# A change to a kernel

A Trainium2 kernel in raw Bass. Each change is traced through the code before it is run; then its result is given, and at the end why.

## The inputs

From the reference program:

~~~python
kernel_name = 'mk_gnn_resnorm_d4_gnn_r8_2a2450'
~~~

The reference program's inputs, by name, type and shape:

~~~text
x: float32 [3750, 128]
src: int32 [123750]
dst: int32 [123750]
edge_attr_10: float32 [123750, 10]
edge_attr_4: float32 [123750, 4]
edge_type_32: int32 [123750]
edge_weight: float32 [123750]
edge_weight1: float32 [123750, 1]
node_vec1: float32 [3750, 1]
L0_gnn_basis1: float32 [8, 128, 128]
L0_gnn_coeff1: float32 [32, 8]
L0_gnn_bias1: float32 [128]
L0_gnn_basis2: float32 [8, 128, 128]
L0_gnn_coeff2: float32 [32, 8]
L0_gnn_bias2: float32 [128]
L1_gnn_weight: float32 [128, 128]
L1_gnn_bias: float32 [128]
L2_gnn_W1: float32 [128, 128]
L2_gnn_as1: float32 [8, 16]
L2_gnn_ad1: float32 [8, 16]
L2_gnn_b1: float32 [128]
L2_gnn_W2: float32 [128, 128]
L2_gnn_as2: float32 [8, 16]
L2_gnn_ad2: float32 [8, 16]
L2_gnn_b2: float32 [128]
L3_gnn_W_sc0: float32 [32, 32]
L3_gnn_W_sc1: float32 [32, 32]
L3_gnn_W_l10: float32 [32, 32]
L3_gnn_W_l11: float32 [32, 32]
L3_gnn_W_l20: float32 [64, 32]
L3_gnn_W_l21: float32 [64, 32]
L3_gnn_W_fc1: float32 [10, 100]
L3_gnn_W_fc2: float32 [100, 128]
~~~

## The kernel

This version passes the check below. Parts that the changes do not touch are left out, as marked.

~~~python
from contextlib import ExitStack, contextmanager
import math
import concourse.bass as bass
from concourse import mybir
F32 = mybir.dt.float32
BF16 = mybir.dt.bfloat16
F16 = mybir.dt.float16
I32 = mybir.dt.int32
ALU = mybir.AluOpType
ACT = mybir.ActivationFunctionType
AX_X = mybir.AxisListType.X
DVE_ENGINE = mybir.EngineType.DVE
P = 128
N, E, D = 3750, 123750, 128
REL, BASES = 32, 8
HEADS, CH = 8, 16
# ... lines 17 to 37 left out
UNIT = 3
# ... lines 39 to 50 left out
BANKS = 6
# ... lines 52 to 82 left out
    def sb(name, shape, dt):
        return ctx.enter_context(nc.sbuf_tensor(f"{tag}_{name}", shape, dt))
# ... lines 85 to 93 left out
    env.ident = env.keep("ident", [P, P], F32)
    env.ident_bf = env.keep("ident_bf", [P, P], BF16)
    env.iota_bf = env.keep("iota_bf", [P, P], BF16)
    env.iota_row = env.keep("iota_row", [P, P], F32)
    env.above = env.keep("above", [P, P], F32)
    env.below = env.keep("below", [P, P], F32)
    env.ones = env.keep("ones", [P, P], F32)
    env.tile_mask = env.keep("tile_mask", [P, SLOT_BUFS], F32)
    env.head_mask = env.keep("head_mask", [P, HEADS], F32)
    env.head_sel = env.keep("head_sel", [P, HEADS], F32)
    env.head_sel_t = env.keep("head_sel_t", [HEADS, P], F32)
    env.head_rows = env.keep("head_rows", [P, P], F32)
    env.tile_sel = env.keep("tile_sel", [P, SLOT_BUFS], F32)
    env.other_tile = env.keep("other_tile", [P, SLOT_BUFS], F32)
    env.first_idx = env.keep("first_idx", [P, FIRSTS], I32)
    env.x = env.keep("x", [P, BLKS + 1, D], F32)
    env.stats = env.keep("stats", [P, BLKS, 6], F32)
    env.mean = env.keep("mean", [P, BLKS], F32)
    env.spread = env.keep("spread", [P, BLKS], F32)
    env.rstd = env.keep("rstd", [P, BLKS], F32)
    env.shift = env.keep("shift", [P, BLKS], F32)
    env.eps = env.keep("eps", [P, 1], F32)
# ... lines 116 to 119 left out
        sb, ps = stage_memory(nc, ctx, "setup")
# ... lines 121 to 186 left out
def sort_edges(env, inp, dst, records, relation_layers, weights_dram, table):
    nc = env.nc
    with ExitStack() as ctx:
        sb, ps = stage_memory(nc, ctx, "sort")
# ... lines 191 to 203 left out
        place_edges(env, records, lo_rows, weights_dram, table, parts)
def one_hots(dve, to, values, digits):
    wide = values.rearrange("p (q i) -> p q i", i=4).unsqueeze(2).to_broadcast(list(to.shape))
    return dve.tensor_tensor(to, wide, digits.unsqueeze(1).to_broadcast(list(to.shape)), ALU.is_equal)
def count_edges(env, inp, dst, records, layers, lo_rows, parts):
# ... lines 209 to 218 left out
    with ExitStack() as ctx:
        sb, ps = stage_memory(nc, ctx, "count")
        ints = {n: sb(f"{n}_i", [P, EC], I32) for n in ("src", "typ")}
        floats = {n: sb(f"{n}_in", [P, EC], F32) for n in ("w", "w1")}
# ... lines 223 to 252 left out
        def _(sp):
# ... lines 254 to 275 left out
            load_lanes(sp, floats["w1"], inp["edge_weight1"].rearrange("e o -> (e o)"), s["loaded"])
# ... lines 277 to 297 left out
        def _(dve):
# ... lines 299 to 301 left out
            for name in ("w", "w1"):
# ... lines 303 to 363 left out
        def _(act):
# ... lines 365 to 375 left out
            act.copy(recs[:, :, R_W1], floats["w1"][:, :])
# ... lines 377 to 397 left out
def place_edges(env, records, lo_rows, weights_dram, table, parts):
# ... lines 399 to 408 left out
    with ExitStack() as ctx:
        sb, ps = stage_memory(nc, ctx, "place")
# ... lines 411 to 440 left out
        table_rows = table.rearrange("(n h r) f -> n h (r f)", h=2, r=REL // 2)
# ... lines 442 to 485 left out
        def _(dve):
            def find_hots(b):
                j = b % 2
                now = slice(b * SB, (b + 1) * SB)
                wide = lo_wide[:, b % lo_bufs, :, :]
# ... lines 491 to 493 left out
                dve.tensor_tensor(hot_lo_t[:, j, :, :], wide, lane.unsqueeze(2).to_broadcast([P, SB, P]), ALU.is_equal)
                for k in range(SB):
                    op = dve.scalar_tensor_tensor(earlier[:, j, k, :], wide[:, k, :], lo_f32[:, b * SB + k:b * SB + k + 1], above,
# ... lines 497 to 646 left out
    env.rel_bias = keep("rel_bias", [P, 1])
    env.gcn_w = keep("gcn_w", [P, D])
    env.gcn_bias = keep("gcn_bias", [P, D])
    env.gat_w = [keep(f"gat_w{k}", [P, TABLE_WIDTH]) for k in range(2)]
    env.gat_bias1 = keep("gat_bias1", [P, 1])
    env.gat_bias2 = keep("gat_bias2", [P, D])
    env.attr = keep("attr", [P, BLKS])
    env.wy = keep("wy", [P, D])
    env.w_out = keep("w_out", [P, 4, D])
    env.fc1 = keep("fc1", [8 * LEN, 8, HID])
    env.w2 = keep("w2", [HID, D + 2 * MUL])
class ReloadAndPrepare(Beside):
    WEIGHTS_AT, X_AT, X_STEP = 140, 90, 4
    def __init__(self, env, inp, records, weights_dram, weights, acc):
        self.env, self.inp, self.records, self.weights_dram, self.weights, self.acc = env, inp, records, weights_dram, weights, acc
    def memory(self, sb, ps):
        env = self.env
# ... lines 664 to 679 left out
        env, inp, s = self.env, self.inp, self.s
# ... lines 681 to 720 left out
    def act(self, act):
        env, s = self.env, self.s
        def weigh(c):
            own = slice(c * PIECE, (c + 1) * PIECE)
            act.wait_ge(self.got[c % 3], 16 * (c // 3 + 1))
            act.copy(env.w1[:, own], self.rec[:, c % 3, :, R_W1])
# ... lines 727 to 754 left out
        env, s = self.env, self.s
# ... lines 756 to 782 left out
    def take(self, dve, c):
        env, s, rec = self.env, self.s, self.rec[:, c % 3, :, :]
        own = slice(c * PIECE, (c + 1) * PIECE)
        dve.wait_ge(self.got[c % 3], 16 * (c // 3 + 1))
        dve.tensor_copy(env.tab_idx[:, own], rec[:, :, R_TAB]).then_inc(s["indexed"], 1)
# ... lines 788 to 793 left out
    def clear(self, dve, acc):
        env, s = self.env, self.s
# ... lines 796 to 804 left out
        for t, fill in ((env.src_idx, 0), (env.tab_idx, 0), (env.dst_rel, 200.0), (env.w, 0.0), (env.w1, 0.0), (env.start, 0.0)):
# ... lines 806 to 808 left out
        env, s = self.env, self.s
# ... lines 810 to 833 left out
def second_table(env, weights, table, hidden, bias, hidden_rows, bases):
# ... lines 835 to 837 left out
    with ExitStack() as ctx:
        sb, ps = stage_memory(nc, ctx, "table2")
# ... lines 840 to 850 left out
        rows = table.rearrange("(n r) f -> n (r f)", r=REL)
# ... lines 852 to 930 left out
def gather_rows(pool, env, table, idx, bufs, landed, free, free_at, count=TILES):
    depth = bufs.shape[1]
    for t in range(count):
        if t >= depth:
            pool.wait_ge(free, free_at(t - depth + 1))
        pool.indirect_dma_start(bufs[:, t % depth, :], None, table,
# ... lines 937 to 950 left out
class ByBases(Beside):
# ... lines 952 to 955 left out
        self.env, self.basis_in, self.coeff_in = env, inp["L0_gnn_basis2"], inp["L0_gnn_coeff2"]
# ... lines 957 to 992 left out
    def clear(self, dve, acc):
        dve.memset(self.coeff[:, :], 0.0).then_inc(self.s["zeroed"], 1)
        dve.tensor_scalar(self.kind_i[:, :], self.env.tab_idx[:, self.FIRST:self.tiles[-1] + 1:self.STEP], REL - 1, None,
# ... lines 996 to 1008 left out
        return q if rest == 0 and 0 <= q < self.QUADS else None
    def pe_at(self, pe, t):
        s = self.s
        n, q = self.turned_at(t, self.TURN), self.quad_at(t, self.KIND)
        if n is not None:
            pe.wait_ge(s["kept"], self.turn_no["rows", n])
            pe.transpose(self.turn_ps[:, 0:P], self.stash(n), self.env.ident[:, :]).then_inc(s["turned"], 1)
        if q is not None:
            pe.wait_ge(s["kinds_made"], q + 1)
            pe.wait_ge(s["kept"], self.turn_no["kinds", q])
            pe.transpose(self.turn_ps[:, P:2 * P], self.kinds[:, :], self.env.ident[:, :]).then_inc(s["turned"], 1)
        q = self.quad_at(t, self.MIX)
        if q is not None:
            if q == 0:
                pe.wait_ge(s["loaded"], 16 * 5)
            pe.wait_ge(s["kept"], self.turn_no["mix", q])
            pe.matmul(self.turn_ps[:, 2 * P:2 * P + 4 * BASES], self.kinds_t[:, :], self.coeff[:, :], start=True,
                      stop=True).then_inc(s["turned"], 1)
        n = self.turned_at(t, self.MULTIPLY)
        if n is not None:
            pe.wait_ge(s["kept"], self.turn_no["rows", n] + 1)
            pe.wait_ge(s["weighed_dve"], n)
            pe.wait_ge(s["weighed_act"], n)
            for j in range(2):
                mm = pe.matmul(self.made_ps[j][:, :], self.rows_t[:, :], self.basis[:, 4 * j:4 * j + 4, :].rearrange("d b f -> d (b f)"),
                               start=True, stop=True)
            mm.then_inc(s["made"], 1)
    def dve_at(self, dve, t):
        s = self.s
        q, n = self.quad_at(t, self.KIND_MADE), self.turned_at(t, self.WEIGH)
        if q is not None:
            dve.tensor_tensor(self.kinds[:, :].rearrange("p (k r) -> p k r", r=REL), over_columns(self.kind[:, 4 * q:4 * q + 4], REL),
                              over_rows(self.env.iota_row[:, 0:REL], 4), ALU.is_equal).then_inc(s["kinds_made"], 1)
        if n is not None:
            dve.wait_ge(s["kept"], self.turn_no["mix", n // 4] + 1)
            dve.wait_ge(s["made"], n + 1)
            for b in range(2):
                dve.tensor_scalar(self.halves[:, b, :], self.made_by(b), self.share_of(n, b), None, ALU.mult)
            dve.drain()
            for b in range(2):
                last = dve.scalar_tensor_tensor(self.parts[:, b, :], self.made_by(2 + b), self.share_of(n, 2 + b), self.halves[:, b, :],
                                                ALU.mult, ALU.add)
            last.then_inc(s["weighed_dve"], 1)
    def act(self, act):
        s, multiplied = self.s, self.env.sig("sum_multiplied")
        for t in range(USED):
            n, q = self.turned_at(t, self.TURN), self.quad_at(t, self.KIND)
            if n is not None:
                act.wait_ge(s["turned"], self.turn_no["rows", n] + 1)
                act.copy(self.rows_t[:, :], self.turn_ps[:, 0:P]).then_inc(s["kept"], 1)
            if q is not None:
                act.wait_ge(s["turned"], self.turn_no["kinds", q] + 1)
                act.copy(self.kinds_t[:, :], self.turn_ps[:, P:2 * P]).then_inc(s["kept"], 1)
            q = self.quad_at(t, self.MIX)
            if q is not None:
                act.wait_ge(s["turned"], self.turn_no["mix", q] + 1)
                act.copy(self.share[:, q % 2, :], self.turn_ps[:, 2 * P:2 * P + 4 * BASES]).then_inc(s["kept"], 1)
            n = self.turned_at(t, self.MULTIPLY)
            if n is not None:
                act.wait_ge(s["kept"], self.turn_no["mix", n // 4] + 1)
                act.wait_ge(s["made"], n + 1)
                if n:
                    act.wait_ge(multiplied.sem, multiplied.at(self.tiles[n - 1] + 1))
                for b in range(4, BASES):
                    last = act.activation(self.parts[:, b - 2, :], self.made_by(b), ACT.Identity, scale=self.share_of(n, b))
                last.then_inc(s["weighed_act"], 1)
    def parts_of(self, pe, t):
        n = self.tiles.index(t)
        pe.wait_ge(self.s["weighed_dve"], n + 1)
        pe.wait_ge(self.s["weighed_act"], n + 1)
        return [self.parts[:, k, :] for k in range(self.PARTS)]
def sum_over_slots(env, tag, idx, table, weight, acc, degree=False, beside=None, banks=BANKS, stream=0, bases=None):
    nc = env.nc
    parts = 2 if degree else 1
    depth = 6
    beside = beside or Beside()
    with ExitStack() as ctx:
        sb, ps = stage_memory(nc, ctx, tag)
        rows = sb("rows", [P, depth, D], F32)
        hot = sb("hot", [P, HOTS, P], F32)
# ... lines 1089 to 1095 stand in the diff
        s = {n: v.sem for n, v in sig.items()}
        v = {n: v.at for n, v in sig.items()}
        beside.memory(sb, ps)
        digits = beside.digits(ps)
        early = bases.tiles if bases else ()
        def gathered(t):
            return len([u for u in range(t % depth, t + 1, depth) if u not in early])
        block = ctx.enter_context(nc.Block(no_gpsimd_drain=True))
        @block.sync
        def _(sp):
            beside.sync(sp)
        @block.gpsimd
        def _(pool):
            for t in range(USED):
                beside.pool_at(pool, t)
                if t in early:
                    continue
                if t >= depth:
                    pool.wait_ge(s["multiplied"], v["multiplied"](t - depth + 1))
                pool.indirect_dma_start(rows[:, t % depth, :], None, table, bass.IndirectOffsetOnAxis(ap=idx[:, t:t + 1], axis=0)
                                        ).then_inc(landed[t % depth].sem, 16)
        @block.scalar
        def _(act):
            beside.act(act)
        @block.vector
        def _(dve):
            def build(t):
                dve.tensor_scalar(hot[:, t % HOTS, :], digits, env.dst_rel[:, t:t + 1], weight[:, t:t + 1],
                                  ALU.is_equal, ALU.mult).then_inc(s["hot_ready"], 1)
            dve.tensor_copy(digits, env.iota_row[:, :])
            beside.clear(dve, acc)
            if degree:
# ... lines 1128 to 1134 stand in the diff
            for t in range(USED):
                at = t + LEAD
                if t == 0 or at % SLOT_BUFS == 0:
                    starts = window_starts(env, at // SLOT_BUFS)
                if t + HOTS - 1 < USED:
                    build(t + HOTS - 1)
                dve.wait_ge(s["multiplied"], v["multiplied"](t + 1))
                dve.wait_ge(s["added"], v["added"](t + banks))
                window = acc[:, :, bass.ds(starts[at % SLOT_BUFS], P)]
                dve.tensor_tensor(window, window, sums[t % banks][:, 0:parts * P].rearrange("p (a n) -> p a n", a=parts),
                                  ALU.add).then_inc(s["added"], 1)
                beside.dve_at(dve, t)
        @block.tensor
        def _(pe):
            beside.pe_first(pe)
            for t in range(USED):
                beside.pe_at(pe, t)
                bank = sums[t % banks]
                if t in early:
                    tile_rows = bases.parts_of(pe, t)
                else:
                    pe.wait_ge(landed[t % depth].sem, landed[t % depth].at(16 * gathered(t)))
                    tile_rows = [rows[:, t % depth, :]]
                pe.wait_ge(s["hot_ready"], v["hot_ready"](t + 1))
                pe.wait_ge(s["added"], v["added"](t + 1))
                if degree:
                    pe.matmul(bank[0:1, P:2 * P], env.ones[:, 0:1], hot[:, t % HOTS, :], start=True, stop=True)
# ... lines 1162 to 1169 stand in the diff
            landed[k].passed(16 * len([t for t in range(k, USED, depth) if t not in early]))
def unit_blocks(u):
    return range(u * UNIT, (u + 1) * UNIT)
def find_spread(dve, env, own):
    (even_mean, even_m2), (odd_mean, odd_m2) = ((env.stats[:, own, k + 1], env.stats[:, own, k + 2]) for k in (0, 3))
    dve.tensor_tensor(env.spread[:, own], even_mean, odd_mean, ALU.subtract)
    dve.tensor_tensor(env.mean[:, own], even_mean, odd_mean, ALU.add)
    dve.tensor_tensor(env.rstd[:, own], even_m2, odd_m2, ALU.add)
    dve.drain()
    dve.scalar_tensor_tensor(env.spread[:, own], env.spread[:, own], 0.25, env.spread[:, own], ALU.mult, ALU.mult)
    dve.drain()
    return dve.scalar_tensor_tensor(env.rstd[:, own], env.rstd[:, own], 1.0 / D, env.spread[:, own], ALU.mult, ALU.add)
def find_shift(dve, env, own):
    dve.reciprocal(env.rstd[:, own], env.rstd[:, own])
    dve.drain()
    return dve.scalar_tensor_tensor(env.shift[:, own], env.mean[:, own], -0.5, env.rstd[:, own], ALU.mult, ALU.mult)
class Finish:
    updates = True
    def memory(self, sb, ps, spare):
        pass
    def pe_first(self, pe):
        pass
    def dve_first(self, dve):
        pass
    def act_first(self, act):
        pass
    def produce(self, pe, to, blk):
        pass
    def update(self, dve, u, made):
        pass
def finish_layer(env, tag, how, table, weights=None, width=None, scale=None):
    nc = env.nc
    with ExitStack() as ctx:
        sb, ps = stage_memory(nc, ctx, tag)
        made = [ps(f"made{j}", [P, 512], F32) for j in range(4)]
        turn = [ps(f"turn{j}", [P, 512], F32) for j in range(2)]
        out = [ps(f"out{j}", [P, 512], F32) for j in range(2)]
        x_t = sb("x_t", [P, 2, UNIT * P], F32)
        rows = sb("rows", [P, BLKS, width], F32) if weights is not None else None
        how.memory(sb, ps, out[1])
        s = {n: env.sig(f"{tag}_{n}").sem for n in (
            "made", "freed", "measured", "rooted", "shifted", "normed", "normed_last", "turned", "kept", "applied", "taken", "taken_dve", "stored")}
        block = ctx.enter_context(nc.Block(no_gpsimd_drain=True))
        freed = s["freed" if how.updates else "normed"]
        taken_by_dve = [u for u in range(UNITS) if u >= UNITS - 2 or (scale is not None and u % 2)]
        taken_by_act = [u for u in range(UNITS) if u not in taken_by_dve]
        def pair_blocks(g):
            return slice(2 * g * UNIT, 2 * (g + 1) * UNIT)
        def before_norm(u, k, b):
            return env.x[:, b, :] if how.updates else made[u % 4][:, k * P:(k + 1) * P]
        def out_rows(u):
            return rows[:, u * UNIT:(u + 1) * UNIT, :], out[u % 2][:, 0:UNIT * width].rearrange("p (b f) -> p b f", b=UNIT)
        def wait_taken(eng, u):
            if u in taken_by_dve:
                eng.wait_ge(s["taken_dve"], taken_by_dve.index(u) + 1)
            else:
                eng.wait_ge(s["taken"], taken_by_act.index(u) + 1)
        @block.tensor
        def _(pe):
            def make(u):
                if u >= 4:
                    pe.wait_ge(freed, u - 3)
                for k, b in enumerate(unit_blocks(u)):
                    mm = how.produce(pe, made[u % 4][:, k * P:(k + 1) * P], b)
                mm.then_inc(s["made"], 1)
            def turn_x(u):
                if u == UNITS - 1:
                    pe.wait_ge(s["normed_last"], 1)
                else:
                    pe.wait_ge(s["normed"], u + 1)
                for k, b in enumerate(unit_blocks(u)):
                    mm = pe.transpose(turn[u % 2][:, k * P:(k + 1) * P], env.x[:, b, :], env.ident[:, :])
                mm.then_inc(s["turned"], 1)
            def apply(u):
                pe.wait_ge(s["kept"], u + 1)
                if u >= 2:
                    wait_taken(pe, u - 2)
                for k in range(UNIT):
                    mm = pe.matmul(out[u % 2][:, k * width:(k + 1) * width], x_t[:, u % 2, k * P:(k + 1) * P],
                                   weights[:, 0:width], start=True, stop=True)
# ... lines 1250 to 1296 left out
                find_shift(dve, env, pair_blocks(g)).then_inc(s["shifted"], 1)
                if weights is not None and 2 * g - 3 in taken_by_dve:
                    take(2 * g - 3)
            u = UNITS - 1
            dve.wait_ge(s["shifted"], PAIRS)
            for k, b in enumerate(unit_blocks(u)):
                last = dve.tensor_scalar(env.x[:, b, :], before_norm(u, k, b), env.rstd[:, b:b + 1], env.shift[:, b:b + 1],
                                         ALU.mult, ALU.add)
            last.then_inc(s["normed_last"], 1)
            if weights is not None:
                for u in taken_by_dve:
                    if u > UNITS - 4:
                        take(u)
        @block.scalar
        def _(act):
            def norm(u):
                act.wait_ge(s["shifted"], u // 2 + 1)
                for k, b in enumerate(unit_blocks(u)):
                    last = act.activation(env.x[:, b, :], before_norm(u, k, b), ACT.Identity, bias=env.shift[:, b:b + 1],
                                          scale=env.rstd[:, b:b + 1])
                last.then_inc(s["normed"], 1)
            def keep(u):
                act.wait_ge(s["turned"], u + 1)
                if u >= 2:
                    act.wait_ge(s["applied"], u - 1)
                act.copy(x_t[:, u % 2, :], turn[u % 2][:, 0:UNIT * P]).then_inc(s["kept"], 1)
            def root(g):
                act.wait_ge(s["measured"], g + 1)
                own = pair_blocks(g)
                act.activation(env.rstd[:, own], env.rstd[:, own], ACT.Sqrt, bias=env.eps[:, 0:1]).then_inc(s["rooted"], 1)
            def take(u):
                act.wait_ge(s["applied"], u + 1)
                to, frm = out_rows(u)
                if scale is None:
                    act.copy(to, frm).then_inc(s["taken"], 1)
                    return
                for k, b in enumerate(unit_blocks(u)):
                    last = act.activation(to[:, k, :], frm[:, k, :], ACT.Identity, scale=scale[:, b:b + 1])
                last.then_inc(s["taken"], 1)
            how.act_first(act)
            root(0)
            for u in range(UNITS + 1):
                if u % 2 and u // 2 + 1 < PAIRS:
                    root(u // 2 + 1)
                if u < UNITS - 1:
                    norm(u)
                if weights is not None:
                    if u:
                        keep(u - 1)
                    if u >= 2 and u - 2 not in taken_by_dve:
                        take(u - 2)
        @block.sync
        def _(sp):
            count = 0
            for g in range(PAIRS):
                last = g == PAIRS - 1
                for part in ((2 * g,), (2 * g + 1,)) if last else ((2 * g, 2 * g + 1),):
                    own, u = slice(part[0] * UNIT, (part[-1] + 1) * UNIT), part[-1]
                    if weights is None:
                        if u == UNITS - 1:
                            sp.wait_ge(s["normed_last"], 1)
                        else:
                            sp.wait_ge(s["normed"], u + 1)
                        frm = env.x
                    else:
                        for v in part:
                            wait_taken(sp, v)
                        frm = rows
                    sp.dma_start(table.rearrange("(b p) f -> p b f", p=P)[:, own, :], frm[:, own, :]).then_inc(s["stored"], 16)
                    count += 1
            sp.wait_ge(s["stored"], 16 * count)
class RelationalEnd(Finish):
    updates = False
    def __init__(self, env, acc):
        self.env, self.acc = env, acc
    def produce(self, pe, to, blk):
        return pe.transpose(to, self.acc[:, 0, blk * P:(blk + 1) * P], self.env.ident[:, :])
def relational_layer(env, inp, records, weights_dram, table, x_table, hidden_rows, acc, flags):
    bases = ByBases(env, inp, acc, flags)
    with ExitStack() as ctx:
# ... lines 1377 to 1383 stand in the diff
class GraphSum(Beside):
    CROSSING_AT = 560
    def __init__(self, env, flags, acc):
        self.env, self.flags, self.acc = env, flags, acc
    def memory(self, sb, ps):
        self.wide = sb("flags_wide", [P, SLOT_BUFS, HEADS], F32)
        self.row_crossed = sb("row_crossed", [P, GRPS], F32)
        self.by_tile = sb("by_tile", [P, 1024], F32)
        self.turn_ps = ps("x_turn", [P, 512], F32)
        self.flag_ps = self.turn_ps
        self.s = {n: self.env.sig(f"graph_{n}").sem for n in ("x_turned", "x_kept", "wide", "turned", "kept", "by_tile", "folded", "crossed")}
    def quads(self):
        return range(-(-NPAD // 512))
    def pe_first(self, pe):
        for q in self.quads():
            if q:
                pe.wait_ge(self.s["x_kept"], q)
            for k, b in enumerate(range(4 * q, min(BLKS, 4 * q + 4))):
                mm = pe.transpose(self.turn_ps[:, k * P:(k + 1) * P], self.env.x[:, b, :], self.env.ident[:, :])
            mm.then_inc(self.s["x_turned"], 1)
    def act(self, act):
        for q in self.quads():
            cols = slice(q * 512, min(NPAD, q * 512 + 512))
            act.wait_ge(self.s["x_turned"], q + 1)
            act.copy(self.acc[:, 0, cols], self.turn_ps[:, 0:cols.stop - cols.start]).then_inc(self.s["x_kept"], 1)
        for g in range(GRPS):
            act.wait_ge(self.s["kept"], g + 1)
            act.copy(self.wide[:, :, :], over_columns(self.env.start[:, g * SLOT_BUFS:(g + 1) * SLOT_BUFS], HEADS)).then_inc(self.s["wide"], 1)
    def clear(self, dve, acc):
        flags, s = self.flags, self.s
        dve.memset(acc[:, 1, :], 0.0)
        dve.memset(acc[:, 0, NPAD:], 0.0)
        last = slice(GRPS * P, None)
        for name, fill in (("goes_on", 0.0), ("reset", -BIG), ("lead", 0.0)):
            dve.memset(flags[name][:, last], fill)
            firsts = flags[name][:, 0:GRPS * P].rearrange("p (g e) -> p g e", e=P)[:, :, 0:1]
            dve.memset(firsts, fill)
        dve.memset(flags["entered"][:, GRPS:], -BIG)
        dve.memset(flags["crossed"][:, :], -BIG)
        dve.memset(self.by_tile[:, TILES:], 0.0)
        dve.drain().then_inc(s["kept"], 1)
        dve.wait_ge(s["x_turned"], len(self.quads()))
        x = self.env.x[:, 0:BLKS, :]
        dve.tensor_tensor(x, x, over_rows(self.env.gcn_bias[:, :], BLKS), ALU.add)
        dve.wait_ge(s["x_kept"], len(self.quads()))
    def pe_at(self, pe, t):
        s = self.s
        g = t // 8
        if t % 8 == 4 and g < GRPS:
            pe.wait_ge(s["wide"], g + 1)
            if g == 0:
                pe.wait_ge(s["x_kept"], len(self.quads()))
            pe.transpose(self.flag_ps[:, 0:P], self.wide[:, :, :].rearrange("p c h -> p (c h)"), self.env.ident[:, :]).then_inc(s["turned"], 1)
        if t in (self.CROSSING_AT, self.CROSSING_AT + 8):
            half = (t - self.CROSSING_AT) // 8
            pe.wait_ge(s["by_tile"], 1)
            if half:
                pe.wait_ge(s["crossed"], 1)
            pe.matmul(self.turn_ps[0:HEADS, :], self.env.head_sel[:, :], self.by_tile[:, half * 512:half * 512 + 512],
                      start=True, stop=True).then_inc(s["folded"], 1)
    def dve_at(self, dve, t):
        flags, s = self.flags, self.s
        g = t // 8
        if t % 8 == 5 and g < GRPS:
            cols = slice(g * P + 1, (g + 1) * P)
            dve.wait_ge(s["turned"], g + 1)
            starts = self.flag_ps[:, 1:P]
            dve.tensor_scalar(flags["goes_on"][:, cols], starts, -1.0, 1.0, ALU.mult, ALU.add)
            dve.tensor_scalar(flags["reset"][:, cols], starts, -BIG, None, ALU.mult)
            dve.tensor_scalar(flags["entered"][:, g:g + 1], self.flag_ps[:, 0:1], -BIG, None, ALU.mult).then_inc(s["kept"], 1)
            dve.drain()
            dve.tensor_tensor_scan(flags["lead"][:, cols], flags["reset"][:, cols], flags["reset"][:, cols], 0.0, ALU.min, ALU.min)
        if t == self.CROSSING_AT - 8:
            ends = flags["lead"][:, 0:GRPS * P].rearrange("p (g e) -> p g e", e=P)[:, :, P - 1:P]
            dve.drain()
            dve.tensor_tensor(self.row_crossed[:, :].unsqueeze(2), ends, flags["entered"][:, 0:GRPS].unsqueeze(2), ALU.min)
            dve.drain()
            dve.tensor_tensor(self.by_tile[:, 0:TILES].rearrange("p (g k) -> p g k", k=SLOT_BUFS),
                              over_columns(self.row_crossed[:, :], SLOT_BUFS), over_rows(self.env.tile_mask[:, :], GRPS),
                              ALU.mult).then_inc(s["by_tile"], 1)
        if t in (self.CROSSING_AT + 4, self.CROSSING_AT + 12):
            half = (t - self.CROSSING_AT) // 8
            cols = slice(half * 512, min(TILES, half * 512 + 512))
            dve.wait_ge(s["folded"], half + 1)
            dve.tensor_copy(flags["crossed"][:, cols], self.turn_ps[0:HEADS, 0:cols.stop - cols.start]).then_inc(s["crossed"], 1)
class GraphEnd(Finish):
    def __init__(self, env, acc):
        self.env, self.acc = env, acc
    def memory(self, sb, ps, spare):
        self.deg_ps = spare
        self.dinv = sb("dinv", [P, BLKS], F32)
        self.turned, self.floored, self.rooted = (self.env.sig(f"gcn_{n}").sem for n in ("deg_turned", "deg_floored", "deg_rooted"))
    def pe_first(self, pe):
        for b in range(BLKS):
            mm = pe.transpose(self.deg_ps[:, b:b + 1], self.acc[0:1, 1, b * P:(b + 1) * P], self.env.ident[0:1, 0:1])
        mm.then_inc(self.turned, 1)
    def dve_first(self, dve):
        dve.wait_ge(self.turned, 1)
        dve.tensor_scalar(self.dinv[:, :], self.deg_ps[:, 0:BLKS], 1.0, None, ALU.max).then_inc(self.floored, 1)
        dve.wait_ge(self.rooted, 1)
        dve.reciprocal(self.dinv[:, :], self.dinv[:, :])
        dve.drain()
    def act_first(self, act):
        act.wait_ge(self.floored, 1)
        act.activation(self.dinv[:, :], self.dinv[:, :], ACT.Sqrt).then_inc(self.rooted, 1)
    def produce(self, pe, to, blk):
        return pe.matmul(to, self.acc[:, 0, blk * P:(blk + 1) * P], self.env.gcn_w[:, :], start=True, stop=True)
    def update(self, dve, u, made):
        for k, b in enumerate(unit_blocks(u)):
            x_blk = self.env.x[:, b, :]
            last = dve.scalar_tensor_tensor(x_blk, made[:, k * P:(k + 1) * P], self.dinv[:, b:b + 1], x_blk, ALU.mult, ALU.add)
# ... lines 1495 to 1501 stand in the diff
    width = D + 2 * HEADS
    with ExitStack() as ctx:
        sb, ps = stage_memory(nc, ctx, tag)
        rows = sb("rows", [P, PHASES * SLOT_BUFS, width], F32)
        scores = sb("scores", [P, PHASES, 2, SLOT_BUFS, HEADS], F32)
        score = sb("score", [P, P], F32)
        own_dst = sb("own_dst", [P, P], F32)
        neg_dst = sb("neg_dst", [P, P], F32)
        so_far = sb("so_far", [P, P], F32)
        next_reset = sb("next_reset", [P, P], BF16)
        largest = sb("largest", [P, P], F32)
        numer = sb("numer", [P, PHASES, P], F32)
        ends = sb("ends", [P, SLOT_BUFS], F32)
        chain = sb("chain", [HEADS, SLOT_BUFS + 1], F32)
        picked = sb("picked", [P, SLOT_BUFS], F32)
        came_in = sb("came_in", [P, 1], F32)
        first_max = sb("first_max", [P, 1], F32)
        drop = sb("drop", [P, SLOT_BUFS], F32)
        factor_row = sb("factor_row", [P, SLOT_BUFS], F32)
        p_col = sb("p_col", [P, P], F32)
        p_wide = sb("p_wide", [P, PHASES, SLOT_BUFS, D], F32)
        factor = sb("factor", [P, PHASES, SLOT_BUFS], F32)
        scaled = sb("scaled", [P, 4, HEADS, CH], F32)
        hot = sb("hot", [P, SLOT_BUFS, P], F32)
        dist = sb("dist", [P, 4, P], F32)
        turn_ps = ps("turn", [P, 2, 256], F32)
        p_ps = [ps(f"p{f}", [P, 512], F32) for f in range(PHASES)]
        small_ps = ps("small", [P, 512], F32)
        fold_ps, spread_ps, factor_ps = (small_ps[:, k * SLOT_BUFS:(k + 1) * SLOT_BUFS] for k in range(3))
        sums = [ps(f"sums{j}", [P, 2, 256], F32) for j in range(3)]
        landed = [env.sig(f"landed{k}") for k in range(PHASES * SLOT_BUFS)]
        names = ("arrived", "scores_staged", "turned", "kept", "ends_ready", "folded", "chained", "spread", "shifted",
                 "exped", "p_turned", "p_ready", "wide_ready", "dist_ready", "hot_ready", "scaled_ready", "multiplied", "added")
        sig = {n: env.sig(f"attend_{n}") for n in names}
        s = {n: x.sem for n, x in sig.items()}
        v = {n: x.at for n, x in sig.items()}
        held = PHASES * SLOT_BUFS
        first_rows = p_wide[:, 0, :, :].rearrange("p k d -> p (k d)")[:, 0:FIRSTS * width].rearrange("p (j f) -> p j f", j=FIRSTS)
        first_wide = p_wide[:, 1, 0:FIRSTS, :].rearrange("p j (k h) -> p j k h", h=HEADS)
        firsts_ps = small_ps[:, 256:256 + HEADS * FIRSTS]
        firsts = {n: env.sig(f"first_{n}") for n in ("gathered", "spread", "turned")}
        block = ctx.enter_context(nc.Block(no_gpsimd_drain=True))
        def tiles_of(g):
            return LAST_TILES if isinstance(g, int) and g == USED_GRPS - 1 else SLOT_BUFS
        def turns_of(g):
            return range(-(-tiles_of(g) // 4))
        @block.gpsimd
        def _(pool):
            for j in range(FIRSTS):
                pool.indirect_dma_start(first_rows[:, j, :], None, table,
                                        bass.IndirectOffsetOnAxis(ap=env.first_idx[:, j:j + 1], axis=0)
                                        ).then_inc(firsts["gathered"].sem, 16)
            gather_rows(pool, env, table, env.src_idx, rows, landed, s["multiplied"],
                        lambda n: v["multiplied"](held + n), count=USED)
        @block.sync
        def _(sp):
            with sp.Fori(0, WHOLE // PHASES) as i:
                for k in range(held):
                    sp.wait_ge(landed[k].sem, i * 16 + landed[k].at(16))
                    sp.sem_inc(s["arrived"], 1)
            for k in range(USED - WHOLE * SLOT_BUFS):
                sp.wait_ge(landed[k].sem, landed[k].at(16 * (WHOLE // PHASES + 1)))
                sp.sem_inc(s["arrived"], 1)
        @block.scalar
        def _(act):
            def take_scores(g, f, turn):
                four = slice(4 * turn, 4 * turn + 4)
                bufs = slice(f * SLOT_BUFS + 4 * turn, f * SLOT_BUFS + 4 * turn + 4)
                if turn == 0:
                    act.wait_ge(s["turned"], g + v["turned"](1))
                act.wait_ge(s["arrived"], g * SLOT_BUFS + v["arrived"](min(4 * turn + 4, tiles_of(g))))
                act.copy(scores[:, f, 0, four, :], rows[:, bufs, D:D + HEADS])
                act.copy(scores[:, f, 1, four, :], rows[:, bufs, D + HEADS:width]).then_inc(s["scores_staged"], 1)
            def stage_resets(g):
                act.copy(next_reset[:, :], flags["reset"][:, bass.ds(g * P + 1, P)])
            def exponentials(g, f):
                act.wait_ge(s["shifted"], g + v["shifted"](1))
                act.activation(numer[:, f, :], score[:, :], ACT.Exp)
                act.activation(factor_row[:, :], drop[:, :], ACT.Exp).then_inc(s["exped"], 1)
                if not isinstance(g, int) or g + 1 < USED_GRPS:
# ... lines 1582 to 1802 left out
def between_attentions(env, acc, table):
# ... lines 1804 to 1806 left out
    with ExitStack() as ctx:
        sb, ps = stage_memory(nc, ctx, "between")
        inverse = sb("inverse", [P, BLKS * HEADS], F32)
        wide = sb("wide", [P, 3, UNIT * HEADS, CH], F32)
# ... lines 1811 to 1821 left out
        def _(pe):
            def spread(u):
# ... lines 1824 to 1826 left out
                for k in range(UNIT):
                    pe_in = wide[:, u % 3, k * HEADS:(k + 1) * HEADS, :].rearrange("p h c -> p (h c)")
# ... lines 1829 to 1863 left out
        def _(act):
            def widen(u):
# ... lines 1866 to 1868 left out
                act.copy(wide[:, u % 3, :, :], over_columns(own, CH)).then_inc(s["widened"], 1)
# ... lines 1870 to 1880 left out
        def _(sp):
            for g in range(PAIRS):
                own = slice(2 * g * UNIT, 2 * (g + 1) * UNIT)
                sp.wait_ge(s["taken"], 2 * g + 2)
                sp.dma_start(table.rearrange("(b p) f -> p b f", p=P)[:, own, :], rows[:, own, :]).then_inc(s["stored"], 16)
# ... lines 1886 to 1888 left out
        self.env, self.acc = env, acc
# ... lines 1890 to 1910 left out
    def sb(name, shape, dt=F32):
        return ctx.enter_context(env.nc.sbuf_tensor(f"flags_{name}", shape, dt))
# ... lines 1913 to 1916 left out
def gat_layer(env, flags, acc, table):
    with ExitStack() as ctx:
        first_dst = ctx.enter_context(env.nc.sbuf_tensor("gat_first_dst", [P, HEADS * FIRSTS], F32))
        attend(env, "gat1sum", table, flags, first_dst, acc, added_to_x=env.gat_bias2[:, :])
        between_attentions(env, acc, table)
        attend(env, "gat2sum", table, flags, first_dst, acc)
def convolve(env, tag, table, records, fc1, w2, acc):
# ... lines 1924 to 1927 left out
    with ExitStack() as ctx:
        sb, ps = stage_memory(nc, ctx, tag)
# ... lines 1930 to 1968 left out
        def _(pool):
            gather_rows(pool, env, table, env.src_idx, rows, landed, s["multiplied"], lambda n: SLOT_BUFS + n, count=USED)
# ... lines 1971 to 2110 left out
        sb, ps = stage_memory(nc, ctx, "tpout")
# ... lines 2112 to 2200 left out
def tensor_layer(env, table, records, out):
    with ExitStack() as ctx:
        acc = ctx.enter_context(env.nc.sbuf_tensor("tp_acc", [P, 3, ACC], F32))
        convolve(env, "conv", table, records, env.fc1, env.w2, acc)
        finish_tensor_layer(env, acc, out)
def build(nc, inp, out):
    with ExitStack() as ctx:
# ... lines 2208 to 2210 left out
        env = Env(nc, ctx)
# ... lines 2212 to 2226 left out
        env.src_idx = env.keep("src_idx", [P, TILES + PHASES * SLOT_BUFS], I32)
        env.dst_rel = env.keep("dst_rel", [P, TILES + SLOT_BUFS], F32)
        env.win = env.keep("win", [1, LEAD + TILES], I32)
# ... lines 2230 to 2232 left out
        env.tab_idx = env.keep("tab_idx", [P, TILES + SLOT_BUFS], I32, till_summed)
        env.w = env.keep("w", [P, TILES + SLOT_BUFS], F32, till_summed)
        env.w1 = env.keep("w1", [P, TILES + SLOT_BUFS], F32, till_summed)
        env.start = env.keep("start", [P, TILES + SLOT_BUFS], F32, till_summed)
# ... lines 2237 to 2264 left out
~~~

## The check

Each version is built for the chip and then run in the instruction-level simulator with its race detector on. The run must end, and the outputs must be finite and agree with the reference within bounds. A version can fail by a data race, a semaphore race, a deadlock, NaN or inf, wrong values, a read of memory that it has not written, or a refusal by the build. The simulator fills memory that was never written with NaN and refuses most reads of bytes that still belong to an earlier tile.

## Change 1, to the kernel above

~~~diff
--- before.py
+++ after.py
@@ -1089,7 +1089,7 @@
         sums = [ps(f"sums{j}", [P, 512], F32) for j in range(banks)]
         if stream:
             streamed = ps("streamed", [P, 512], F32)
-            wide = sb("wide", [P, stream], BF16)
+            wide = sb("wide", [P, 4, P], BF16)
         landed = [env.sig(f"landed{k}") for k in range(depth)]
         names = ("hot_ready", "multiplied", "added")
         sig = {n: env.sig(f"sum_{n}") for n in names}
@@ -1128,7 +1128,7 @@
                 for bank in sums:
                     dve.memset(bank[:, P:2 * P], 0.0)
             if stream:
-                dve.memset(wide[:, :], 0.0)
+                dve.tensor_copy(wide[:, :, :], env.x[:, 0:4, :])
             dve.drain().then_inc(s["added"], banks)
             for t in range(HOTS - 1):
                 build(t)
@@ -1162,8 +1162,8 @@
                 for k, part in enumerate(tile_rows):
                     mm = pe.matmul(bank[:, 0:P], part, hot[:, t % HOTS, :], start=k == 0, stop=k == len(tile_rows) - 1)
                 mm.then_inc(s["multiplied"], 1)
-                if stream:
-                    pe.matmul(streamed[:, 0:stream], wide[:, 0:P], wide[:, :], start=True, stop=True)
+                for _ in range(stream):
+                    pe.matmul(streamed[:, :], wide[:, 0, :], wide[:, :, :].rearrange("p b f -> p (b f)"), start=True, stop=True)
         for n, count in (("hot_ready", USED), ("multiplied", USED), ("added", USED + banks)):
             sig[n].passed(count)
         for k in range(depth):
@@ -1377,7 +1377,7 @@
         weights = ctx.enter_context(env.nc.sbuf_tensor("rel_weights", [P, REL, D], F32))
         acc1 = ctx.enter_context(env.nc.sbuf_tensor("rel_acc", [P, 1, ACC], F32))
         prepare = ReloadAndPrepare(env, inp, records, weights_dram[REL:2 * REL, :], weights, acc)
-        sum_over_slots(env, "relsum1", env.tab_idx, table, env.w1, acc1, beside=prepare, banks=4)
+        sum_over_slots(env, "relsum1", env.tab_idx, table, env.w1, acc1, beside=prepare, banks=4, stream=2)
         second_table(env, weights, table, acc1[:, 0, :], inp["L0_gnn_bias1"], hidden_rows, bases)
     sum_over_slots(env, "relsum2", env.tab_idx, table, env.w1, acc[:, 0:1, :], beside=bases, banks=4, bases=bases)
     finish_layer(env, "relout", RelationalEnd(env, acc), x_table)
@@ -1495,7 +1495,7 @@
         return last
 def gcn_layer(env, x_in, flags, acc, table):
     sum_over_slots(env, "gcnsum", env.src_idx, x_in, env.w, acc, degree=True, beside=GraphSum(env, flags, acc),
-                   banks=5)
+                   banks=5, stream=2)
     finish_layer(env, "gcnout", GraphEnd(env, acc), table, env.gat_w[0], TABLE_WIDTH)
 def attend(env, tag, table, flags, first_dst, acc, added_to_x=None):
     nc = env.nc
~~~

### Trace

1. The hunks, in order.
 - `wide` changes from `[P, stream]` to `[P, 4, P]` BF16, 1024 bytes per partition, beside the PSUM tile `streamed`.
 - Its fill changes from `dve.memset` to `dve.tensor_copy(wide[:, :, :], env.x[:, 0:4, :])`, a new read of `env.x`.
 - The tensor queue issues `stream` matmuls per tile into `streamed[:, :]`, where it issued one.
 - `relsum1` gains `stream=2`, with `banks=4`.
 - `gcnsum` gains `stream=2`, with `banks=5`, `degree=True` and `GraphSum`.

2. Are the matmul operands legal? The stationary operand `wide[:, 0, :]` is [128, 128] BF16. The moving operand is [128, 4*128] = [128, 512] BF16. The output is [128, 512] F32 = 2048 bytes, exactly one bank. The Trainium skill allows 512 output columns per matmul within one 2 KiB bank. The rearranged slices are contiguous, and the copy has equal [128, 4, 128] shapes with an F32 to BF16 cast, so both instructions are legal.

3. Does PSUM still fit? In `gcnsum`, `sums` takes 5 banks, `streamed` 1 and `turn_ps` 1, which makes 7. `digits` comes from `beside.digits(ps)`, whose body is left out; one bank at most would give 8 of 8. In `relsum1` there are 4 + 1 plus `digits` and the left-out tiles of `ReloadAndPrepare.memory`. No overflow is visible. SBUF grows by 1 KiB, and its total cannot be formed.

4. Do the streamed matmuls disturb the sums? At t=0 the queue waits for `landed[0]`, `hot_ready` and `added`, issues the sum matmul with the `multiplied` increment, then two matmuls into `streamed`. At t=7 with 5 banks the sum uses `sums[2]`, and `streamed` is still a separate bank. The last tile behaves alike. Each matmul has `start=True, stop=True`; PSUM writes of the tensor queue land in issue order, and nothing reads `streamed`. The `multiplied` increment stays on the sum matmul, so its count per tile remains one.

5. Is `wide` complete before the tensor engine reads it? The copy stands before `dve.drain().then_inc(s["added"], banks)`. For t=0 the tensor queue waits for `v["added"](1)`, reached only by that increment of 4 or 5. That read is closed by the drain.

6. Is the source `env.x` complete in `relsum1`? The printed writers of `env.x` in `finish_layer` run after `relsum1`. Setup, the sort stage and the body of `ReloadAndPrepare` (with `X_AT`) are left out, so an earlier writer can be neither shown nor excluded.

7. Is `env.x` complete in `gcnsum`? Before this stage the `relout` norm writes all blocks, so initialization is satisfied. Inside `GraphSum.clear`, however, the vector queue waits for `x_turned`, then issues `dve.tensor_tensor(x, x, over_rows(self.env.gcn_bias[:, :], BLKS), ALU.add)`, where `x` is `self.env.x[:, 0:BLKS, :]`. That writes blocks 0 to 3 among the rest.

8. What stands between that write and the new read? First `dve.wait_ge(s["x_kept"], len(self.quads()))`. Its increments come from `act.copy(self.acc[:, 0, cols], ...)`, which depends on the transposes alone. The add carries no `then_inc`, so this wait says nothing of the add's completion. Next come five `dve.memset(bank[:, P:2 * P], 0.0)`, which signal nothing, and then the copy.

9. Does a drain fall in between? The one in `clear`, `dve.drain().then_inc(s["kept"], 1)`, is issued before the add. The next is after the copy. The earlier `memset` of `wide` read nothing, so that final drain sufficed for it; the replacement now makes a read-after-write on `env.x[:, 0:4, :]`.

10. Does program order on the vector queue cover it? The Trainium skill says that its pipeline flush does not make a same-engine read-after-write safe, and asks for a semaphore. It measured that one intervening vector operation removed the stale read on silicon, so the five memsets may hide it there. They are not a completion wait, and the kernel itself puts `dve.drain()` between dependent steps, as in `find_spread` and before the scan in `dve_at`. A detector working from waits and drains finds this pair unordered.

11. Other accesses to `env.x` there: the transposes in `pe_first` only read it, and they end before `x_turned` is complete. Both waiting chains still progress, so no cycle arises. `streamed` and `wide` feed no output, so the values would not shift.

12. Ranking: the unordered vector pair in `gcnsum` holds on every schedule. An unwritten `env.x` in `relsum1` would be met earlier but rests on unseen lines. The forecast is a data race on `env.x[:, 0:4, :]` between the bias add and the new copy.

Verdict before the run: it fails with a data race (chance of passing: 13 in 100).

### Result

The version failed with a data race.

~~~text
RaceCondition: Single-core race (core 0)
READ(x) without proper synchronization with prior op WRITE(x) which is DVE instruction #7344, but this READ is only synchronized with DVE instructions through #7343.
Prior Instruction I-62076 : DVE TensorTensor wait:S[graph_x_turned_3]>=8 out=[dt.float32@x_set:[[3968, 128], [1, 3840]]] in=[dt.float32@x_set:[[3968, 128], [1, 3840]], dt.float32@gcn_bias_set:[[128, 128], [0, 30], [1, 128]]] op=AluOpType.add 
Current Instruction I-62083 : DVE TensorCopy out=[dt.bfloat16@gcnsum_wide_set:[[512, 128], [1, 512]]] in=[dt.float32@x_set:[[3968, 128], [1, 512]]] 
~~~

## Trying a fix

Step 9 found this fault. In the message, I-62076 is its bias add, called DVE instruction #7344 in the READ line, and I-62083 its copy into `gcnsum_wide_set`, synchronized only through #7343. A drain directly before the copy supplies the missing completion.

~~~diff
--- before.py
+++ after.py
@@ -1129,4 +1129,5 @@
                     dve.memset(bank[:, P:2 * P], 0.0)
             if stream:
+                dve.drain()
                 dve.tensor_copy(wide[:, :, :], env.x[:, 0:4, :])
             dve.drain().then_inc(s["added"], banks)
~~~

The new `dve.drain()` completes the add before the copy reads `env.x`, as the drains in `find_spread` do for their pairs. It waits on no other queue and adds no increment or memory, so counts and space stay. The error arose in `gcnsum`, which suggests that `relsum1` already ran clean. A fault later in `gcnsum` or after it, around `streamed` or `wide`, could still be hidden, but none is visible. Chance of passing: 91 in 100.

The patched version passed the check.

The pass confirms that the added `dve.drain()` orders the bias add before the copy; the patched version was not run on a chip. It cures the fault and keeps every line of the change. It also orders the copy after all the vector work before it, in `relsum1` too, where the detector had reported nothing. A drain after the add in `GraphSum.clear` would spare `relsum1`; no run tested that place.

## Why change 1 failed

The deciding rule is that program order on one engine does not make a read after a write safe. It comes from the skill page on VectorE, and the message shows that the detector applies it. Before the change `stream` was 0 in `gcnsum`, so no fill of `wide` ran there, and the first drain after the add came ahead of later reads of `env.x`.

Harm on a chip is not indicated: the skill page measured that one intervening DVE op removed the stale read, and here five memsets intervene.

The trace in hindsight. Steps 7 and 8 decided it, with the places of the drains in step 9, and these hold. Step 1 is wrong that the tensor queue issued one matmul per tile into `streamed`, and step 9 that an earlier `memset` of `wide` relied on the final drain: `stream` defaults to 0 and neither call passed it, so in these two stages neither ran before the change. Step 6 rested on left-out lines; the detector reported nothing there and the patched version keeps the copy from `env.x` in `relsum1`, so that doubt closes for the check. Step 3 rested on the unseen `digits` and `ReloadAndPrepare.memory`; the kernel was built, so the space sufficed. Step 10 correctly kept the measured effect of an intervening operation apart from the detector's rule.

To carry over. When a change adds a VectorE read of a live tensor, find the last write of the bytes read. For a write on the same queue require a drain or a completion wait between them, and for a write on another queue in the same Block a completion wait; a wait on another engine's semaphore that does not depend on that write does not count.
